# A change to a kernel

A Trainium2 kernel in Tile. Each change is traced through the code before it is run; then its result is given, and at the end why.

## The inputs

From the reference program:

~~~python
kernel_name = 'mk_perceiver_d1_seqx_r2_420c5b'
~~~

The reference program's inputs, by name, type and shape:

~~~text
x: float32 [8, 64, 512]
ctx_1024: float32 [8, 1601, 512]
L0_xattn_Wq: float32 [512, 512]
L0_xattn_Wk: float32 [512, 512]
L0_xattn_Wv: float32 [512, 512]
L0_xattn_gru_wih: float32 [1536, 512]
L0_xattn_gru_whh: float32 [1536, 512]
L0_xattn_gru_bih: float32 [1536]
L0_xattn_gru_bhh: float32 [1536]
L0_xattn_slot_norm_w: float32 [512]
L0_xattn_input_norm_w: float32 [512]
L0_attn_Wqkv: float32 [1536, 512]
L0_attn_bqkv: float32 [1536]
L0_attn_Wo: float32 [512, 512]
L0_attn_bo: float32 [512]
L0_ffn_router_w: float32 [512, 8]
L0_ffn_router_b: float32 [8]
L0_ffn_routed_w1: float32 [8, 512, 256]
L0_ffn_routed_w3: float32 [8, 512, 256]
L0_ffn_routed_w2: float32 [8, 256, 512]
L0_ffn_shared_w1: float32 [2, 512, 256]
L0_ffn_shared_w3: float32 [2, 512, 256]
L0_ffn_shared_w2: float32 [2, 256, 512]
~~~

## The kernel

This version passes the check below.

~~~python
from contextlib import ExitStack
import concourse.bass as bass
import concourse.tile as tile
from concourse import mybir
from concourse.bass import ts
from concourse.masks import make_identity
from concourse._compat import with_exitstack
F32 = mybir.dt.float32
I32 = mybir.dt.int32
AF = mybir.ActivationFunctionType
ALU = mybir.AluOpType
AX = mybir.AxisListType
P = 128
D = 512
DC = D // P
B, S = 8, 64
NPAIR = B * S // P
M = 1601
MT = 12
TAIL = M - MT * P
NMT = MT + 1
ITERS = 3
HEADS, HD = 16, 32
E, E_SH, HF = 8, 2, 256
TOP = 2
DX = D + 2
NB_MOST = 12
NB = (TOP * B * S + E * (P - 1)) // P
RSQRT_SEED = 0x5F3759DF
GROUPS = ((0, 384), (384, 768), (768, 1152), (1152, M))
GW = max(hi - lo for lo, hi in GROUPS)
@with_exitstack
def perceiver_kernel(
    ctx: ExitStack,
    tc: tile.TileContext,
    x, ctxp, wq, wk, wv, wihT, whhT, bih, bhh, snw, inw,
    wqkvT, bqkv, woT, bo,
    rw, rb, w1, w3, w2, sw1, sw3, sw2,
    out,
):
    nc = tc.nc
    const = ctx.enter_context(tc.tile_pool(name="const", bufs=1))
    big = ctx.enter_context(tc.tile_pool(name="big", bufs=1))
    small = ctx.enter_context(tc.tile_pool(name="small", bufs=3))
    ps = ctx.enter_context(tc.tile_pool(name="ps", bufs=4, space=bass.MemoryType.PSUM))
    dram = ctx.enter_context(
        tc.tile_pool(name="dram", bufs=1, space=bass.MemoryType.DRAM)
    )
    phase = ctx.enter_context(ExitStack())
    def phase_pool(name):
        phase.close()
        return phase.enter_context(tc.tile_pool(name=name, bufs=1, reuse_waits="tile"))
    SLOTS = {"w": (7, NPAIR * DX), "nat": (5, 4 * D), "ctxT": (5, 4 * D)}
    def chunk(name, tag="w"):
        bufs, width = SLOTS[tag]
        return big.tile([P, width], F32, tag=tag, name=name, bufs=bufs)
    def chunk3(name, tag="w", a=DC):
        return chunk(name, tag)[:, :2048].rearrange("p (a f) -> p a f", a=a)
    def bank(name, tag="ring"):
        return ps.tile([P, 512], F32, tag=tag, name=name)
    copies = [0]
    def evacuate(dst, src):
        copies[0] += 1
        if copies[0] % 2:
            nc.vector.tensor_copy(dst, src)
        else:
            nc.scalar.copy(dst, src)
    def rsqrt(dst, v, n, name):
        nc.vector.tensor_scalar(
            dst.bitcast(I32), v.bitcast(I32), 1, None, ALU.logical_shift_right
        )
        nc.vector.tensor_scalar(
            dst.bitcast(I32), dst.bitcast(I32), -1.0, float(RSQRT_SEED), ALU.mult, ALU.add
        )
        t = small.tile([P, 2 * NMT], F32, tag="newton", name=f"newton_{name}")[:, :n]
        for _ in range(3):
            nc.vector.tensor_mul(t, dst, dst)
            nc.vector.scalar_tensor_tensor(t, t, -0.5, v, ALU.mult, ALU.mult)
            nc.vector.scalar_tensor_tensor(dst, t, 1.5, dst, ALU.add, ALU.mult)
    ident = const.tile([P, P], F32, name="ident")
    make_identity(nc, ident)
    def transpose4(src, name, rows=P, tag="ring"):
        pt = bank(f"tr_{name}", tag).rearrange("p (c m) -> p c m", c=DC)
        for c in range(DC):
            nc.tensor.transpose(pt[:, c, :rows], src[:rows, ts(c, P)], ident[:rows, :rows])
        return pt[:, :, :rows]
    xall = const.tile([P, NPAIR, D], F32, name="xall")
    def queue(dst, src):
        return tc.keep_in_program_order(nc.sync.dma_start(dst, src))
    def load_w(src, j, name, eng=None, dst=None):
        t = chunk3(name) if dst is None else dst
        issue = eng if eng is queue else eng.dma_start
        issue(t, src[:, ts(j, 512)].rearrange("(c p) f -> p c f", p=P))
        return t
    wq_s, wk_s = chunk3("wq", "nat"), chunk3("wk", "nat")
    for c in range(DC):
        nc.scalar.dma_start(wq_s[:, c, :], wq[ts(c, P), :])
        queue(wk_s[:, c, :], wk[ts(c, P), :])
    snw_s = const.tile([P, DC], F32, name="snw_s")
    inw_s = const.tile([P, DC], F32, name="inw_s")
    with nc.allow_non_contiguous_dma(reason="two short vectors onto partitions"):
        nc.gpsimd.dma_start(snw_s, snw.rearrange("(c p) -> p c", p=P))
        nc.gpsimd.dma_start(inw_s, inw.rearrange("(c p) -> p c", p=P))
    queue(xall, x.rearrange("(t p) d -> p t d", p=P))
    qscale = const.tile([P, DC], F32, name="qscale")
    nc.vector.tensor_scalar_mul(qscale, inw_s, float(D) ** -0.5)
    rw_s = const.tile([P, DC, E], F32, name="rw_s")
    nc.gpsimd.dma_start(rw_s, rw.rearrange("(c p) e -> p c e", p=P))
    wih_s = [chunk3("wih_0"), chunk3("wih_1")]
    wvv = load_w(wv, 0, "wv", queue)
    load_w(wihT, 0, "wih_0", queue, wih_s[0])
    rb_b = const.tile([P, E], F32, name="rb_b")
    nc.gpsimd.dma_start(rb_b, rb.partition_broadcast(P))
    ones = const.tile([P, 1], F32, name="ones")
    nc.gpsimd.memset(ones, 1.0)
    def matmul4(dst, lhsT, rhs, start=True, stop=True):
        for c in range(DC):
            nc.tensor.matmul(
                dst, lhsT=lhsT(c), rhs=rhs(c),
                start=start and c == 0, stop=stop and c == DC - 1,
            )
    pw = [bank(f"pwqk_{dc}") for dc in range(DC)]
    for c in range(DC):
        for dc in range(DC):
            nc.tensor.matmul(
                pw[dc], lhsT=wq_s[:, c, ts(dc, P)], rhs=wk_s[:, c, :],
                start=c == 0, stop=c == DC - 1,
            )
    def layernorm(src, name, n=1):
        mv = small.tile([P, NPAIR, 2], F32, tag="mv", name=f"mv_{name}")
        for i in range(n):
            st = small.tile([P, 6], F32, tag="bnst", name=f"bnst_{name}_{i}")
            nc.vector.bn_stats(st, src[:, i, :])
            nc.vector.bn_aggr(mv[:, i, :], st)
        v = small.tile([P, NPAIR], F32, tag="lnv", name=f"lnv_{name}")[:, :n]
        r = small.tile([P, NPAIR], F32, tag="lnr", name=f"lnr_{name}")[:, :n]
        nc.vector.tensor_scalar_add(v, mv[:, :n, 1], 1e-5)
        rsqrt(r, v, n, f"ln_{name}")
        return mv, r
    def normalised(dst, src, mv, r, i):
        nc.vector.tensor_scalar(
            dst, src, mv[:, i, 0:1], r[:, i : i + 1], ALU.subtract, ALU.mult
        )
    mv0, r0 = layernorm(xall, "in", NPAIR)
    kept = [
        [
            dram.tile([P, DC * (hi - lo)], F32, name=f"kept_{b}_{g}")
            for g, (lo, hi) in enumerate(GROUPS)
        ]
        for b in range(B)
    ]
    rms_of, inv_of = {}, {}
    lead = [(t, it) for t in (0, 2) for it in range(ITERS)]
    trail = [(t, it) for t in (1, 3) for it in range(ITERS)]
    stages = [("X", lead[0]), ("Y", lead[0])]
    for n in range(len(trail)):
        both = trail[n : n + 1] + lead[n + 1 : n + 2]
        stages += [("X", u) for u in both] + [("Y", u) for u in both]
    tiles = {}
    held = {"nat": 0, "tail": 0, "ctxT": 0}
    plan = {"nat": [], "tail": [], "ctxT": []}
    BUFS = {"nat": SLOTS["nat"][0], "tail": 2, "ctxT": SLOTS["ctxT"][0]}
    for pos, (half, (t, it)) in enumerate(stages):
        if half == "Y" or it == 0:
            for k in range(3):
                for j in range(2):
                    plan["nat"].append((pos, ("row", half, t, it, j, k)))
            for j in range(2):
                plan["tail"].append((pos, ("row", half, t, it, j, 3)))
        if half == "X":
            for g in range(len(GROUPS)):
                for j in range(2):
                    plan["ctxT"].append((pos, ("col" if it else "made", half, t, it, j, g)))
    def load(key):
        kind, half, t, it, j, k = key
        b, name = 2 * t + j, f"{2 * t + j}_{k}_{half}{it}"
        if kind == "col":
            lo, hi = GROUPS[k]
            ct = chunk(f"pT_{name}", "ctxT")[:, : DC * (hi - lo)]
            queue(ct, kept[b][k])
            tiles[key] = ct.rearrange("p (c m) -> p c m", c=DC)
        elif k < 3:
            c = chunk(f"pn_{name}", "nat").rearrange("p (a f) -> p a f", a=4)
            src = ctxp[b, : MT * P, :].rearrange("(p i) d -> p i d", i=MT)
            queue(c, src[:, 4 * k : 4 * k + 4, :])
            tiles[key] = c
        else:
            tl = big.tile([P, D], F32, tag="tail", name=f"tail_{name}", bufs=BUFS["tail"])
            queue(tl[:TAIL], ctxp[b, MT * P :, :])
            tiles[key] = tl
    def pump():
        while True:
            ready = [
                (q[0][0], tag) for tag, q in plan.items()
                if q and q[0][1][0] != "made" and held[tag] < BUFS[tag]
            ]
            if not ready:
                return
            tag = min(ready)[1]
            held[tag] += 1
            load(plan[tag].pop(0)[1])
    def done(tag, n=1):
        held[tag] -= n
        pump()
    def row_tile(half, t, it, j, i):
        c = tiles[("row", half, t, it, j, i // 4)]
        return c[:, i % 4, :] if i < MT else c[:TAIL]
    def row_used(i):
        if i % 4 == 3:
            done("nat")
        elif i == MT:
            done("tail")
    def prepare(t):
        ss = small.tile([P, NMT, 2], F32, tag="pss", name=f"pss_{t}", bufs=4)
        nc.gpsimd.memset(ss, 0.0)
        for g, (lo, hi) in enumerate(GROUPS):
            for j in range(2):
                b = 2 * t + j
                key = plan["ctxT"].pop(0)[1]
                assert key == ("made", "X", t, 0, j, g)
                held["ctxT"] += 1
                ct = chunk(f"pT_{b}_{g}_a", "ctxT")[:, : DC * (hi - lo)]
                c3 = ct.rearrange("p (c m) -> p c m", c=DC)
                for i in range(lo // P, (hi + P - 1) // P):
                    src = row_tile("X", t, 0, j, i)
                    k = src.shape[0]
                    junk = work.tile([P, D], F32, tag="junk", name=f"junk_{b}_{i}")
                    nc.scalar.activation(
                        junk[:k], src, AF.Square, accum_out=ss[:k, i, j : j + 1]
                    )
                    evacuate(
                        c3[:, :, i * P - lo : i * P - lo + k],
                        transpose4(src, f"p_{b}_{i}", k, "gate"),
                    )
                    row_used(i)
                nc.gpsimd.dma_start(kept[b][g], ct)
                tiles[key] = c3
            yield g
        v = small.tile([P, NMT, 2], F32, tag="pv", name=f"pv_{t}", bufs=2)
        nc.vector.tensor_scalar(v, ss, 1.0 / D, 1e-6, ALU.mult, ALU.add)
        ri = const.tile([P, NMT, 2], F32, name=f"inv_{t}")
        flat = "p i j -> p (i j)"
        rsqrt(ri.rearrange(flat), v.rearrange(flat), 2 * NMT, f"p_{t}")
        rms = const.tile([P, NMT, 2], F32, name=f"rms_{t}")
        nc.vector.tensor_mul(rms, v, ri)
        inv_of[t], rms_of[t] = ri, rms
    bq_t = const.tile([P, 3 * HEADS], F32, name="bq_t")
    b_i = const.tile([P, 3 * D], F32, name="b_i")
    b_hn = const.tile([P, D], F32, name="b_hn")
    nc.gpsimd.dma_start(b_i, bih.partition_broadcast(P))
    nc.gpsimd.dma_start(b_hn, bhh[2 * D :].partition_broadcast(P))
    work = phase_pool("slot_work")
    held["nat"] = 2
    pump()
    load_w(wihT, 1, "wih_1", queue, wih_s[1])
    wih_2 = []
    for c, tag in enumerate(("r", "z", "sT", "quT")):
        w = work.tile([P, D], F32, tag=tag, name=f"wih_2_{c}", bufs=1 if c < 2 else 2)
        queue(w, wihT[ts(c, P), 2 * D :])
        wih_2.append(w)
    wqk = chunk3("wqk")
    for dc in range(DC):
        if dc % 2:
            nc.vector.tensor_scalar_mul(wqk[:, dc, :], pw[dc], snw_s[:, dc : dc + 1])
        else:
            nc.scalar.mul(wqk[:, dc, :], pw[dc], snw_s[:, dc : dc + 1])
    b_h = work.tile([P, NMT * P], F32, tag="wide", name="b_h", bufs=3)[:, : 2 * D]
    nc.gpsimd.dma_start(b_h, bhh[: 2 * D].partition_broadcast(P))
    nc.vector.tensor_add(b_i[:, : 2 * D], b_i[:, : 2 * D], b_h)
    slots_of, sT_of = {}, {}
    def attend(t, it, first=lambda g: None):
        n = f"{t}_{it}"
        slots = slots_of[t]
        sT = work.tile([P, DC, P], F32, tag="sT", name=f"sT_{n}", bufs=2)
        nc.vector.tensor_copy(sT, transpose4(slots, f"s_{n}"))
        sT_of[t] = sT
        ss = small.tile([P, 1], F32, tag="sss", name=f"sss_{n}")
        junk = work.tile([P, D], F32, tag="junk", name=f"junk_{n}")
        nc.scalar.activation(junk, slots, AF.Square, accum_out=ss)
        nc.vector.tensor_scalar(ss, ss, 1.0 / D, 1e-6, ALU.mult, ALU.add)
        ri = small.tile([P, 1], F32, tag="sri", name=f"sri_{n}")
        pq = bank(f"pq_{n}")
        matmul4(pq, lambda c: sT[:, c, :], lambda c: wqk[:, c, :])
        q = work.tile([P, D], F32, tag="nat", name=f"q_{n}", bufs=2)
        nc.scalar.copy(q, pq)
        rsqrt(ri, ss, 1, f"s_{n}")
        qT = work.tile([P, DC, P], F32, tag="quT", name=f"qT_{n}", bufs=2)
        nc.vector.tensor_mul(
            qT, transpose4(q, f"q_{n}"), qscale.unsqueeze(2).to_broadcast([P, DC, P])
        )
        raw = work.tile([P, NMT * P], F32, tag="wide", name=f"raw_{n}", bufs=3)
        for g, (lo, hi) in enumerate(GROUPS):
            first(g)
            sc = bank(f"sc_{n}_{g}")[:, : hi - lo]
            cols = [tiles[("col" if it else "made", "X", t, it, j, g)] for j in range(2)]
            for c in range(DC):
                for j in range(2):
                    nc.tensor.matmul(
                        sc[j * S : (j + 1) * S, :],
                        lhsT=qT[:, c, ts(j, S)], rhs=cols[j][:, c, :],
                        start=c == 0, stop=c == DC - 1,
                    )
            done("ctxT", 2)
            nc.scalar.mul(raw[:, lo:hi], sc, ri)
        e = work.tile([P, NMT * P], F32, tag="wide", name=f"e_{n}", bufs=3)
        mx = small.tile([P, 2 * NMT], F32, tag="mx", name=f"mx_{n}")
        sm = small.tile([P, 2 * NMT], F32, tag="sm", name=f"sm_{n}")
        inv = inv_of[t].rearrange("p i j -> p (i j)")
        rms = rms_of[t].rearrange("p i j -> p (i j)")
        part = work.tile([P, P], F32, tag="part", name=f"part_{n}", bufs=2)
        for lo in range(0, NMT, 4):
            hi = min(lo + 4, NMT)
            k = P if lo < MT else TAIL
            pt = bank(f"tr_e_{n}_{lo}")[:k, : (hi - lo) * P]
            for i in range(lo, hi):
                nc.tensor.transpose(pt[:, ts(i - lo, P)], raw[:, i * P : i * P + k], ident)
            r, w = slice(2 * lo, 2 * hi), 2 * (hi - lo)
            def rows3(v):
                return v.rearrange("p (r k) -> p r k", k=S)
            def wide(v):
                return v[:k, r].unsqueeze(2).to_broadcast([k, w, S])
            ee = rows3(e[:k, lo * P : hi * P])
            mxr, smr = mx[:k, r], sm[:k, r]
            nc.vector.reduce_max(mxr, rows3(pt), axis=AX.X)
            nc.vector.tensor_sub(ee, rows3(pt), wide(mx))
            nc.vector.tensor_mul(ee, ee, wide(inv))
            nc.scalar.activation(ee, ee, AF.Exp)
            nc.vector.reduce_sum(smr, ee, axis=AX.X)
            nc.vector.reciprocal(smr, smr)
            nc.vector.tensor_mul(smr, smr, inv[:k, r])
            nc.vector.tensor_mul(ee, ee, wide(sm))
            prod = raw[:k, lo * P : hi * P]
            nc.gpsimd.tensor_mul(rows3(prod), ee, wide(rms))
            if hi - lo > 1:
                nc.gpsimd.tensor_add(prod[:, : 2 * P], prod[:, : 2 * P], prod[:, 2 * P :])
                one = part if lo == 0 else prod[:, :P]
                nc.gpsimd.tensor_add(one, prod[:, :P], prod[:, P : 2 * P])
            if lo:
                nc.gpsimd.tensor_add(part[:k], part[:k], prod[:, :P])
        return e.rearrange("p (i k) -> p i k", k=P), part
    def recur(t, it):
        n = f"{t}_{it}"
        banks = [bank(f"{g}_{n}", "gate") for g in ("pr", "pz", "phn", "pxn")]
        for j, pg in enumerate(banks[:3]):
            matmul4(
                pg, lambda c: sT_of[t][:, c, :], lambda c: whh_s[j][:, c, :], stop=j == 2
            )
        return banks
    def update(t, it, att, banks=None):
        n = f"{t}_{it}"
        e, part = att
        slots = slots_of[t]
        H = D // 2
        pu, rs = bank(f"pu_{n}"), bank(f"rs_{n}")
        for i in range(NMT):
            k = P if i < MT else TAIL
            for j in range(2):
                nc.tensor.matmul(
                    pu[j * S : (j + 1) * S, :],
                    lhsT=e[:k, i, ts(j, S)], rhs=row_tile("Y", t, it, j, i),
                    start=i == 0, stop=i == MT,
                )
                row_used(i)
        tc.keep_in_program_order(
            nc.tensor.matmul(rs[:, :1], lhsT=part, rhs=ones, start=True, stop=True)
        )
        pr, pz, phn, pxn = banks or recur(t, it)
        cs = small.tile([P, 1], F32, tag="cs", name=f"cs_{n}")
        nc.vector.tensor_scalar_add(cs, rs[:, :1], 1e-6)
        nc.vector.reciprocal(cs, cs)
        upd = work.tile([P, D], F32, tag="nat", name=f"upd_{n}", bufs=2)
        nc.vector.tensor_scalar_mul(upd[:, :H], pu[:, :H], cs)
        nc.scalar.mul(upd[:, H:], pu[:, H:], cs)
        uT = work.tile([P, DC, P], F32, tag="quT", name=f"uT_{n}", bufs=2)
        nc.vector.tensor_copy(uT, transpose4(upd, f"u_{n}"))
        for j, pg in enumerate((pr, pz, pxn)):
            matmul4(
                pg, lambda c: uT[:, c, :], lambda c: wvi[j][:, c, :], start=j == 2
            )
        r = work.tile([P, D], F32, tag="r", name=f"r_{n}")
        z = work.tile([P, D], F32, tag="z", name=f"z_{n}")
        new = work.tile([P, D], F32, tag="slots", name=f"slots_{t}_{it + 1}", bufs=4)
        nc.vector.tensor_add(new, phn, b_hn)
        nc.vector.tensor_add(r, pr, b_i[:, :D])
        nc.scalar.activation(r, r, AF.Tanh, scale=0.5)
        nc.vector.tensor_add(z, pz, b_i[:, D : 2 * D])
        nc.scalar.activation(z, z, AF.Tanh, scale=0.5)
        nc.vector.scalar_tensor_tensor(new, r, 1.0, new, ALU.add, ALU.mult)
        nc.vector.scalar_tensor_tensor(r, new, 0.5, pxn, ALU.mult, ALU.add)
        nc.vector.tensor_add(r, r, b_i[:, 2 * D :])
        nc.scalar.activation(r, r, AF.Tanh)
        nc.vector.tensor_sub(new, slots, r)
        nc.vector.scalar_tensor_tensor(new, z, 1.0, new, ALU.add, ALU.mult)
        nc.vector.scalar_tensor_tensor(new, new, 0.5, r, ALU.mult, ALU.add)
        slots_of[t] = new
        if it == ITERS - 1:
            add = nc.vector if (t, it) == trail[-1] else nc.gpsimd
            add.tensor_add(xall[:, t, :], xall[:, t, :], new)
    wvi = [chunk3(f"wvi_{j}") for j in range(3)]
    whh_s = []
    def fold_values(j):
        for dc in range(DC):
            pw = bank(f"pwvi_{j}_{dc}")
            matmul4(
                pw, lambda c: wvv[:, c, ts(dc, P)],
                lambda c: wih_s[j][:, c, :] if j < 2 else wih_2[c],
            )
            nc.scalar.mul(wvi[j][:, dc, :], pw, inw_s[:, dc : dc + 1])
    def start_group(g):
        if g % 2:
            return
        for n in (g, g + 1):
            next(columns)
            if g == 0:
                fold_values(n)
        if g == 0:
            whh_s.extend(load_w(whhT, j, f"whh_{j}", queue) for j in range(2))
        if g:
            for _ in columns:
                pass
    att = {}
    for pos, (half, (t, it)) in enumerate(stages[:-1]):
        if pos == 1:
            fold_values(2)
            whh_s.append(load_w(whhT, 2, "whh_2", queue))
        if half == "Y":
            update(t, it, att.pop(t))
            continue
        if it == 0:
            slots_of[t] = work.tile([P, D], F32, tag="slots", name=f"slots_{t}_0", bufs=4)
            normalised(slots_of[t], xall[:, t, :], mv0, r0, t)
            columns = prepare(t)
            if pos == 0:
                done("nat", 2)
                att[t] = attend(t, it, start_group)
                continue
            for _ in columns:
                pass
        att[t] = attend(t, it)
    NI = 8
    A = 4
    scale = float(HD) ** -0.5
    bq_n = work.tile([P, DX], F32, tag="junk", name="bq_n")[: 3 * HEADS, :P]
    bq_n = bq_n.rearrange("n (q c) -> n q c", q=4)
    for q in range(4):
        queue(bq_n[:, q, :], bqkv.rearrange("(n c) -> n c", c=HD))
    wqkv_s = [
        load_w(wqkvT, j, f"wqkv_{j}", queue, chunk3(f"wqkv_{j}", "ctxT")) for j in range(3)
    ]
    wo_s = load_w(woT, 0, "wo", queue, chunk3("wo", "ctxT"))
    pb = bank("tr_bq")
    nc.tensor.transpose(
        pb[:, : 3 * HEADS], bq_n.rearrange("n q c -> n (q c)"), ident[: 3 * HEADS, : 3 * HEADS]
    )
    nc.vector.tensor_copy(bq_t, pb[:, : 3 * HEADS])
    heads_of, vn_of, psc_of, po_of = {}, {}, {}, {}
    def attn_qkv(t, mv, r, i, tag):
        hx = work.tile([P, D], F32, tag="nat", name=f"ha_{t}", bufs=2)
        normalised(hx, xall[:, t, :], mv, r, i)
        hT = work.tile([P, DC, P], F32, tag="quT", name=f"haT_{t}", bufs=2)
        nc.scalar.copy(hT, transpose4(hx, f"ha_{t}"))
        heads = chunk(f"heads_{t}", tag)
        tr = []
        for j in range(3):
            pp = bank(f"pqkv_{t}_{j}")
            matmul4(pp, lambda c: hT[:, c, :], lambda c: wqkv_s[j][:, c, :])
            blk = work.tile([P, D], F32, tag="slots", name=f"qkvT_{t}_{j}", bufs=4)
            nc.vector.transpose(blk, pp)
            re = heads[:, ts(j, D)].rearrange("p (i g a) -> p i g a", i=NI, a=A)
            bias = bq_t[:, ts(j, HEADS)].unsqueeze(2).unsqueeze(3)
            nc.gpsimd.tensor_add(
                re.rearrange("p i g a -> p g i a"),
                blk.rearrange("p (g i a) -> p g i a", g=HEADS, a=A),
                bias.to_broadcast([P, HEADS, NI, A]),
            )
            tr.append(re.rearrange("p i g a -> p i (g a)"))
        pv = bank(f"pv_{t}").rearrange("p (i c) -> p i c", i=4)
        for ip in range(4):
            nc.tensor.transpose(
                pv[:, ip, :], tr[2][:, 2 * ip : 2 * ip + 2, :].rearrange("p i s -> p (i s)"),
                ident,
            )
        if t % 2 == 0:
            wide = work.tile([P, NMT * P], F32, tag="wide", name=f"vn_{t}", bufs=3)
            vn_of[t], vn_of[t + 1] = (
                wide[:, ts(h, D)].rearrange("p (i c) -> p i c", i=4) for h in range(2)
            )
        nc.scalar.copy(vn_of[t], pv)
        heads_of[t] = tr
    def attn_scores(tp):
        psc = [
            bank(f"psc_{tp}_{q}", "gate").rearrange("p (i t) -> p i t", t=64) for q in range(4)
        ]
        for h in range(2):
            qT, kT, _ = heads_of[2 * tp + h]
            for i in range(NI):
                for q in range(4):
                    r = slice(q * 32, (q + 1) * 32)
                    nc.tensor.matmul(
                        psc[q][h * 64 : h * 64 + 64, i, :],
                        lhsT=qT[r, i, :], rhs=kT[r, i, :], start=True, stop=True,
                    )
        psc_of[tp] = psc
    def attn_softmax(tp):
        psc = psc_of[tp]
        po = po_of[tp] = [
            bank(f"po_{tp}_{par}").rearrange("p (h s) -> p h s", h=2) for par in range(2)
        ]
        for q in range(4):
            mx = small.tile([P, NI], F32, tag="amx", name=f"amx_{tp}_{q}", bufs=2)
            nc.vector.reduce_max(mx, psc[q], axis=AX.X)
            e = work.tile([P, NI, 64], F32, tag="sT", name=f"ae_{tp}_{q}", bufs=2)
            nc.vector.tensor_sub(e, psc[q], mx.unsqueeze(2).to_broadcast([P, NI, 64]))
            nc.scalar.activation(e, e, AF.Exp, scale=scale)
            sm = small.tile([P, NI], F32, tag="asm", name=f"asm_{tp}_{q}", bufs=2)
            nc.vector.reduce_sum(sm, e, axis=AX.X)
            nc.vector.reciprocal(sm, sm)
            nc.vector.tensor_mul(e, e, sm.unsqueeze(2).to_broadcast([P, NI, 64]))
            pt = bank(f"pat_{tp}_{q}").rearrange("p (i s) -> p i s", i=4)
            for ip in range(4):
                nc.tensor.transpose(
                    pt[:, ip, :],
                    e[:, 2 * ip : 2 * ip + 2, :].rearrange("p i s -> p (i s)"),
                    ident,
                )
            eT = work.tile([P, 4, P], F32, tag="nat", name=f"aeT_{tp}_{q}", bufs=2)
            nc.scalar.copy(eT, pt)
            for ip in range(4):
                for h in range(2):
                    for par in range(2):
                        r = slice(par * 64, par * 64 + 64)
                        nc.tensor.matmul(
                            po[par][q * 32 : q * 32 + 32, h, ts(ip, 64)],
                            lhsT=vn_of[2 * tp + h][r, ip, ts(q, 32)],
                            rhs=eT[r, ip, ts(h, 64)],
                            start=True, stop=True,
                        )
    def attn_out(tp):
        po = po_of[tp]
        for h in range(2):
            t = 2 * tp + h
            oT = work.tile([P, HEADS, 4, 2, A], F32, tag="slots", name=f"oT_{t}", bufs=4)
            for par in range(2):
                copy = (nc.vector.tensor_copy, nc.scalar.copy)[par]
                copy(
                    oT[:, :, :, par, :].rearrange("p g i a -> p i g a"),
                    po[par][:, h, :].rearrange("p (i g a) -> p i g a", i=4, a=A),
                )
            on = work.tile([P, D], F32, tag="nat", name=f"on_{t}", bufs=2)
            nc.vector.transpose(on, oT.rearrange("p g i r a -> p (g i r a)"))
            onT = work.tile([P, DC, P], F32, tag="quT", name=f"onT_{t}", bufs=2)
            nc.scalar.copy(onT, transpose4(on, f"on_{t}"))
            pp = bank(f"pwo_{t}")
            matmul4(pp, lambda c: onT[:, c, :], lambda c: wo_s[:, c, :])
            nc.vector.tensor_add(xall[:, t, :], pp, xall[:, t, :])
    NT = NPAIR * P
    HC = HF // P
    lg = const.tile([P, NPAIR, E], F32, name="lg")
    def load_expert(n, tags, wa, wb, wc, behind=lambda inst: inst):
        up = chunk3(f"up_{n}", tags[0])
        behind(queue(up[:, :, :HF], wa.rearrange("(c p) f -> p c f", p=P)))
        queue(up[:, :, HF:], wb.rearrange("(c p) f -> p c f", p=P))
        dn = chunk(f"dn_{n}", tags[1])[:, : HC * D].rearrange("p (c f) -> p c f", c=HC)
        queue(dn, wc.rearrange("(c p) f -> p c f", p=P))
        return up, dn
    def ffn_norm(tp):
        mv, r = layernorm(xall[:, 2 * tp : 2 * tp + 2, :], f"ffn_{tp}", 2)
        for h in range(2):
            t = 2 * tp + h
            normalised(rows_h[:, t, :D], xall[:, t, :], mv, r, h)
            nc.scalar.copy(hT[:, :, ts(t, P)], transpose4(rows_h[:, t, :D], f"hf_{t}"))
            nc.gpsimd.tensor_copy(rows_of[1][:, t, :D], rows_h[:, t, :D])
        for h in range(2):
            t = 2 * tp + h
            pl = bank(f"pl_{t}")
            matmul4(pl[:, :E], lambda c: hT[:, c, ts(t, P)], lambda c: rw_s[:, c, :])
            nc.vector.tensor_add(lg[:, t, :], pl[:, :E], rb_b)
    def gated(dst, th, pa, pb):
        nc.scalar.activation(th, pa, AF.Tanh, scale=0.5)
        nc.vector.scalar_tensor_tensor(th, th, 1.0, pa, ALU.add, ALU.mult)
        nc.vector.scalar_tensor_tensor(dst, th, 0.5, pb, ALU.mult, ALU.mult)
    def shared_up(e, tp, tags):
        up = shared[e][0]
        n = f"s{e}_{tp}"
        cols = ts(tp, 2 * P)
        g = chunk(f"g_{n}", tags[1])[:, :D] if tags[1] in SLOTS else work.tile(
            [P, D], F32, tag=tags[1], name=f"g_{n}", bufs=3
        )
        g = g.rearrange("p (c m) -> p c m", c=HC)
        for hc in range(HC):
            pab = bank(f"pab_{n}_{hc}")
            pa, pb = pab[:, : 2 * P], pab[:, 2 * P :]
            matmul4(pa, lambda c: up[:, c, ts(hc, P)], lambda c: hT[:, c, cols])
            matmul4(pb, lambda c: up[:, c, ts(HC + hc, P)], lambda c: hT[:, c, cols])
            th = work.tile([P, D], F32, tag=tags[0], name=f"th_{n}_{hc}")[:, : 2 * P]
            gated(g[:, hc, :], th, pa, pb)
        return g
    def shared_down(e, tp, g, at=lambda add: add()):
        dn = shared[e][1]
        for h in range(2):
            t = 2 * tp + h
            py = bank(f"py_s{e}_{tp}_{h}")
            for hc in range(HC):
                nc.tensor.matmul(
                    py, lhsT=g[:, hc, ts(h, P)], rhs=dn[:, hc, :],
                    start=hc == 0, stop=hc == HC - 1,
                )
            at(lambda t=t, py=py: tc.keep_in_program_order(
                nc.vector.tensor_add(xall[:, t, :], py, xall[:, t, :])
            ))
    mv, r = layernorm(xall[:, :2, :], "att_01", 2)
    attn_qkv(0, mv, r, 0, "w")
    attn_qkv(1, mv, r, 1, "ctxT")
    update(*trail[-1], att.pop(trail[-1][0]))
    attn_scores(0)
    mv, r = layernorm(xall[:, 2:3, :], "att_2")
    attn_qkv(2, mv, r, 0, "nat")
    bo_b = big.tile([P, D], F32, tag="tail", name="bo_b", bufs=BUFS["tail"])
    queue(bo_b, bo.partition_broadcast(P))
    for t in range(3):
        nc.gpsimd.tensor_add(xall[:, t, :], xall[:, t, :], bo_b)
    xbuf = dram.tile([NB * P, DX], F32, name="xbuf")
    back = dram.tile([TOP * NPAIR * P, D], F32, name="back")
    zeros = work.tile([P, DX], F32, tag="junk", name="zeros")
    nc.gpsimd.memset(zeros, 0.0)
    nc.gpsimd.memset(zeros[:, D : D + 1].bitcast(I32), TOP * NPAIR * P)
    tc.keep_in_program_order(nc.gpsimd.dma_start(
        xbuf.rearrange("(b p) d -> p b d", p=P),
        zeros.unsqueeze(1).to_broadcast([P, NB, DX]),
    ))
    hT = chunk3("hT")
    rows_of = []
    for i in range(TOP):
        rows = chunk(f"rows_{i}")[:, : NPAIR * DX].rearrange("p (t d) -> p t d", d=DX)
        nc.gpsimd.iota(
            rows[:, :, D].bitcast(I32), pattern=[[P, NPAIR]], base=i * NPAIR * P,
            channel_multiplier=1,
        )
        rows_of.append(rows)
    rows_h = rows_of[0]
    shared = [
        load_expert(f"s{e}", ("w", "nat"), sw1[e], sw3[e], sw2[e]) for e in range(E_SH)
    ]
    room = big.tile([P, D], F32, tag="tail", name="room", bufs=BUFS["tail"])
    taken = [0]
    def part_of(*shape):
        n = shape[0] * shape[-1] if len(shape) > 1 else shape[0]
        lo = taken[0]
        taken[0] += n
        v = room[:, lo : lo + n]
        return v.rearrange("p (t e) -> p t e", e=shape[-1]) if len(shape) > 1 else v
    before, every, numbers = part_of(P), part_of(P), part_of(NB)
    rank, base = part_of(NPAIR, E), part_of(NPAIR, E)
    sums = [part_of(E + E) for _ in range(4)]
    nc.gpsimd.memset(room, 0.0)
    nc.gpsimd.memset(before, 1.0)
    nc.gpsimd.affine_select(
        out=before, in_=before, compare_op=ALU.is_ge, fill=0.0, base=-1,
        pattern=[[1, P]], channel_multiplier=-1,
    )
    nc.gpsimd.memset(every, 1.0)
    for n in range(NB):
        nc.gpsimd.memset(numbers[:, n : n + 1], float(n))
    for e in range(E):
        nc.gpsimd.memset(rank[:, :, e : e + 1], float(E - e))
    attn_softmax(0)
    mv, r = layernorm(xall[:, 3:4, :], "att_3")
    attn_qkv(3, mv, r, 0, "nat")
    nc.gpsimd.tensor_add(xall[:, 3, :], xall[:, 3, :], bo_b)
    attn_scores(1)
    attn_out(0)
    attn_softmax(1)
    ffn_norm(0)
    attn_out(1)
    g_00 = shared_up(0, 0, ("z", "nat"))
    ffn_norm(1)
    work = phase_pool("ffn_work")
    def const_tile(shape, name, dtype=F32):
        return work.tile(shape, dtype, tag=name, name=name)
    def e_tile(name):
        return const_tile([P, NPAIR, E], name)
    def row(name, dtype=F32):
        return const_tile([P, NPAIR], name, dtype)
    def wide(v):
        return v.unsqueeze(2).to_broadcast([P, NPAIR, E])
    hot, top = [], []
    left = lg
    for i in range(TOP):
        m = row(f"top{i}")
        nc.vector.reduce_max(m, left, axis=AX.X)
        o = e_tile(f"hot{i}")
        nc.vector.tensor_tensor(o, left, wide(m), ALU.is_equal)
        nc.vector.tensor_mul(o, o, rank)
        first = row(f"first{i}")
        nc.vector.reduce_max(first, o, axis=AX.X)
        nc.vector.tensor_tensor(o, o, wide(first), ALU.is_equal)
        hot.append(o)
        top.append(m)
        if i == 0:
            left = e_tile("left")
            nc.vector.scalar_tensor_tensor(left, o, -3.0e38, lg, ALU.mult, ALU.add)
    picked = e_tile("picked")
    nc.vector.tensor_add(picked, hot[0], hot[1])
    sums_00 = []
    shared_down(0, 0, g_00, sums_00.append)
    pc = bank("counts")
    flat = "p t e -> p (t e)"
    nc.tensor.matmul(
        pc[:, : NPAIR * E], lhsT=before, rhs=picked.rearrange(flat), start=True, stop=True
    )
    nc.tensor.matmul(
        pc[:, NPAIR * E : 2 * NPAIR * E], lhsT=every, rhs=picked.rearrange(flat),
        start=True, stop=True,
    )
    tot = e_tile("tot")
    nc.vector.tensor_copy(tot.rearrange(flat), pc[:, NPAIR * E : 2 * NPAIR * E])
    for t in range(1, NPAIR):
        nc.vector.tensor_add(base[:, t, :], base[:, t - 1, :], tot[:, t - 1, :])
    count = const_tile([P, E], "count")
    nc.vector.tensor_add(count, base[:, NPAIR - 1, :], tot[:, NPAIR - 1, :])
    blocks = sums[0][:, E:]
    nc.vector.tensor_scalar(blocks, count, 0.0, None, ALU.is_gt)
    for n in range(1, NT // P):
        nc.vector.scalar_tensor_tensor(
            blocks, count, float(n * P), blocks, ALU.is_gt, ALU.add
        )
    for i, shift in enumerate((1, 2, 4)):
        nc.vector.tensor_add(
            sums[i + 1][:, E:], sums[i][:, E:], sums[i][:, E - shift : 2 * E - shift]
        )
    end, begin = sums[3][:, E:], sums[3][:, E - 1 : 2 * E - 1]
    owner = const_tile([P, NB, E], "owner")
    nc.vector.tensor_tensor(
        owner, end.unsqueeze(1).to_broadcast([P, NB, E]),
        numbers.unsqueeze(2).to_broadcast([P, NB, E]), ALU.is_le,
    )
    own = const_tile([P, NB], "own")
    nc.vector.reduce_sum(own, owner, axis=AX.X)
    nc.vector.tensor_scalar(own, own, float(E - 1), None, ALU.min)
    own_i = const_tile([P, NB], "own_i", I32)
    nc.vector.tensor_copy(own_i, own)
    used = const_tile([P, 1], "used", I32)
    nc.vector.tensor_copy(used, end[:, E - 1 :])
    nc.vector.tensor_add(base.rearrange(flat), base.rearrange(flat), pc[:, : NPAIR * E])
    nc.vector.scalar_tensor_tensor(
        base, begin.unsqueeze(1).to_broadcast([P, NPAIR, E]), float(P), base,
        ALU.mult, ALU.add,
    )
    place = []
    for i in range(TOP):
        nc.vector.tensor_mul(hot[i], hot[i], base)
        at = row(f"at{i}")
        nc.vector.reduce_sum(at, hot[i], axis=AX.X)
        at_i = row(f"place{i}", I32)
        nc.vector.tensor_copy(at_i, at)
        place.append(at_i)
    g1, g2 = (rows[:, :, D + 1] for rows in rows_of)
    nc.vector.tensor_sub(g2, top[1], top[0])
    nc.scalar.activation(g2, g2, AF.Exp)
    nc.vector.tensor_scalar_add(g1, g2, 1.0)
    nc.vector.reciprocal(g1, g1)
    nc.vector.tensor_mul(g2, g2, g1)
    sent = []
    for t in range(NPAIR):
        for i in range(TOP):
            at = bass.IndirectOffsetOnAxis(ap=place[i][:, t : t + 1], axis=0)
            s = nc.gpsimd.indirect_dma_start(
                out=xbuf[:], out_offset=at, in_=rows_of[i][:, t, :], in_offset=None
            )
            if sent:
                tc.declare_no_dep(s.ins, group="sent", reason="rows of distinct places")
            tc.add_to_no_dep_group("sent", s.ins)
            sent.append(s)
    def behind(inst, those, reason="rows of the blocks"):
        for s in those:
            tc.add_manual_dep(
                inst.ins, s.ins.name,
                mybir.DependencyInfo(
                    mybir.DependencyClass.Sync, mybir.DependencyReason.DATA
                ),
                reason=reason,
            )
    def behind_sent(inst):
        behind(inst, sent)
    for add in sums_00:
        add()
    def block_up(n):
        xb = work.tile([P, DX], F32, tag="xb", name=f"xb_{n}", bufs=6)
        behind_sent(nc.gpsimd.dma_start(xb, xbuf[ts(n, P), :]))
        e = nc.sync.value_load(own_i[0:1, n : n + 1], min_val=0, max_val=E - 1)
        up, dn = load_expert(
            f"b{n}", ("ctxT", ("nat", "w")[n % 2]), *(w[bass.ds(e, 1)].rearrange("o d f -> (o d) f") for w in (w1, w3, w2)),
            *([behind_sent] if n == 1 else []),
        )
        xT = work.tile([P, DC, P], F32, tag="xT", name=f"xT_{n}", bufs=3)
        evacuate(xT, transpose4(xb[:, :D], f"xb_{n}"))
        pab = bank(f"pab_{n}", "gate")
        matmul4(pab, lambda c: xT[:, c, :], lambda c: up[:, c, :])
        th = work.tile([P, HF], F32, tag="thb", name=f"th_{n}", bufs=2)
        g = work.tile([P, HF], F32, tag="gb", name=f"g_{n}", bufs=2)
        gated(g, th, pab[:, :HF], pab[:, HF:])
        return xb, g, dn
    def block_down(n, xb, g, dn):
        pt = bank(f"tr_g_{n}")[:, :HF].rearrange("p (c m) -> p c m", c=HC)
        for c in range(HC):
            nc.tensor.transpose(pt[:, c, :], g[:, ts(c, P)], ident)
        gT = work.tile([P, HC, P], F32, tag="gT", name=f"gT_{n}", bufs=2)
        nc.vector.tensor_copy(gT, pt)
        py = bank(f"py_{n}", "gate")
        for c in range(HC):
            nc.tensor.matmul(
                py, lhsT=gT[:, c, :], rhs=dn[:, c, :], start=c == 0, stop=c == HC - 1
            )
        y = work.tile([P, D], F32, tag="y", name=f"y_{n}", bufs=3)
        nc.scalar.mul(y, py, xb[:, D + 1 :])
        s = nc.gpsimd.indirect_dma_start(
            out=back[:], in_=y, in_offset=None,
            out_offset=bass.IndirectOffsetOnAxis(ap=xb[:, D : D + 1].bitcast(I32), axis=0),
            bounds_check=TOP * NPAIR * P - 1, oob_is_err=False,
        )
        if n < NB_MOST:
            if returned:
                tc.declare_no_dep(s.ins, group="returned", reason="rows of distinct places")
            tc.add_to_no_dep_group("returned", s.ins)
            returned.append(s)
    returned = []
    later = []
    for e, tp in ((0, 1), (1, 0), (1, 1)):
        later.append((e, tp, shared_up(e, tp, ("th", "g"))))
        if e == 0:
            shared_down(*later.pop())
    def run_blocks(lo, hi):
        up_next = block_up(lo)
        for n in range(lo, hi):
            now = up_next
            if n + 1 < hi:
                up_next = block_up(n + 1)
            block_down(n, *now)
    run_blocks(0, 4)
    _, (total,) = nc.values_load_multi_w_load_instructions(
        used[0:1, 0:1], min_val=E, max_val=NB, bass_reorder=False
    )
    run_blocks(4, NB_MOST)
    with tc.If(total > NB_MOST):
        run_blocks(NB_MOST, NB)
    for part in later:
        shared_down(*part)
    for t in (1, 0, 3, 2):
        y2 = chunk(f"back_{t}", "ctxT")[:, : TOP * D].rearrange("p (i d) -> p i d", i=TOP)
        behind(
            queue(y2, back.rearrange("(i t p) d -> p t i d", t=NPAIR, p=P)[:, t]),
            returned, "results of the blocks",
        )
        parts = [y2[:, 0, :]]
        if t % 2:
            parts.append(y2[:, 1, :])
        else:
            nc.gpsimd.tensor_add(y2[:, 0, :], y2[:, 0, :], y2[:, 1, :])
        for y in parts:
            tc.keep_in_program_order(
                nc.vector.tensor_add(xall[:, t, :], xall[:, t, :], y)
            )
        nc.scalar.dma_start(out[ts(t, P), :], xall[:, t, :])
def kernel(**inputs):
    import numpy as np
    import concourse.bacc as bacc
    from concourse.bass_utils import run_bass_kernel_spmd as run
    given = {k: np.asarray(v) for k, v in inputs.items()}
    xa = {k[len("L0_xattn_"):]: v for k, v in given.items() if k.startswith("L0_xattn_")}
    at = {k[len("L0_attn_"):]: v for k, v in given.items() if k.startswith("L0_attn_")}
    ff = {k[len("L0_ffn_"):]: v for k, v in given.items() if k.startswith("L0_ffn_")}
    def by_kind(w):
        return np.moveaxis(w.reshape(HEADS, 3, HD, -1), 1, 0).reshape(w.shape)
    arrays = {
        "x": given["x"].reshape(B * S, D),
        "ctxp": given["ctx_1024"],
        "wq": xa["Wq"], "wk": xa["Wk"], "wv": xa["Wv"],
        "wihT": xa["gru_wih"].T, "whhT": xa["gru_whh"].T,
        "bih": xa["gru_bih"], "bhh": xa["gru_bhh"],
        "snw": xa["slot_norm_w"], "inw": xa["input_norm_w"],
        "wqkvT": by_kind(at["Wqkv"]).T, "bqkv": by_kind(at["bqkv"]),
        "woT": at["Wo"].T, "bo": at["bo"],
        "rw": ff["router_w"], "rb": ff["router_b"],
        "w1": ff["routed_w1"], "w3": ff["routed_w3"], "w2": ff["routed_w2"],
        "sw1": ff["shared_w1"], "sw3": ff["shared_w3"], "sw2": ff["shared_w2"],
    }
    arrays = {k: np.ascontiguousarray(v) for k, v in arrays.items()}
    nc = bacc.Bacc("TRN2", target_bir_lowering=False, num_devices=1)
    args = [
        nc.dram_tensor(f"in_{k}", v.shape, mybir.dt.from_np(v.dtype), kind="ExternalInput").ap()
        for k, v in arrays.items()
    ]
    out = nc.dram_tensor("out", (B * S, D), F32, kind="ExternalOutput").ap()
    with tile.TileContext(nc) as tc:
        perceiver_kernel(tc, *args, out)
    r = run(nc, [{f"in_{k}": v for k, v in arrays.items()}], core_ids=[0])
    return np.asarray(r.results[0]["out"]).reshape(B, S, D)
~~~

## The check

Each version is built for the chip and then run in the instruction-level simulator with its race detector on. The run must end, and the outputs must be finite and agree with the reference within bounds. A version can fail by a data race, a semaphore race, a deadlock, NaN or inf, wrong values, a read of memory that it has not written, or a refusal by the build. The simulator fills memory that was never written with NaN and refuses most reads of bytes that still belong to an earlier tile. Tile gives a tile its slot at its first write; tiles of one tag take their slots in the order in which the code first writes them, while other ready work may be reordered; a deadlock over slots is found when the kernel is built.

## Change 1, to the kernel above

~~~diff
--- before.py
+++ after.py
@@ -152,10 +152,10 @@
     rms_of, inv_of = {}, {}
     lead = [(t, it) for t in (0, 2) for it in range(ITERS)]
     trail = [(t, it) for t in (1, 3) for it in range(ITERS)]
-    stages = [("X", lead[0]), ("Y", lead[0])]
-    for n in range(len(trail)):
-        both = trail[n : n + 1] + lead[n + 1 : n + 2]
-        stages += [("X", u) for u in both] + [("Y", u) for u in both]
+    stages = [("X", lead[0]), ("X", trail[0]), ("Y", lead[0])]
+    for n in range(1, len(lead)):
+        stages += [("X", lead[n]), ("Y", trail[n - 1]), ("X", trail[n]), ("Y", lead[n])]
+    stages.append(("Y", trail[-1]))
     tiles = {}
     held = {"nat": 0, "tail": 0, "ctxT": 0}
     plan = {"nat": [], "tail": [], "ctxT": []}
@@ -230,7 +230,7 @@
                     )
                     evacuate(
                         c3[:, :, i * P - lo : i * P - lo + k],
-                        transpose4(src, f"p_{b}_{i}", k, "gate"),
+                        transpose4(src, f"p_{b}_{i}", k, "ring" if t else "gate"),
                     )
                     row_used(i)
                 nc.gpsimd.dma_start(kept[b][g], ct)
@@ -268,7 +268,7 @@
     nc.gpsimd.dma_start(b_h, bhh[: 2 * D].partition_broadcast(P))
     nc.vector.tensor_add(b_i[:, : 2 * D], b_i[:, : 2 * D], b_h)
     slots_of, sT_of = {}, {}
-    def attend(t, it, first=lambda g: None):
+    def attend(t, it, first=lambda g: None, behind_q=lambda: None):
         n = f"{t}_{it}"
         slots = slots_of[t]
         sT = work.tile([P, DC, P], F32, tag="sT", name=f"sT_{n}", bufs=2)
@@ -281,6 +281,7 @@
         ri = small.tile([P, 1], F32, tag="sri", name=f"sri_{n}")
         pq = bank(f"pq_{n}")
         matmul4(pq, lambda c: sT[:, c, :], lambda c: wqk[:, c, :])
+        behind_q()
         q = work.tile([P, D], F32, tag="nat", name=f"q_{n}", bufs=2)
         nc.scalar.copy(q, pq)
         rsqrt(ri, ss, 1, f"s_{n}")
@@ -338,12 +339,14 @@
             if lo:
                 nc.gpsimd.tensor_add(part[:k], part[:k], prod[:, :P])
         return e.rearrange("p (i k) -> p i k", k=P), part
-    def recur(t, it):
+    def recur(t, it, js=(0, 1, 2), banks=None):
         n = f"{t}_{it}"
-        banks = [bank(f"{g}_{n}", "gate") for g in ("pr", "pz", "phn", "pxn")]
-        for j, pg in enumerate(banks[:3]):
+        if banks is None:
+            banks = [bank(f"{g}_{n}", "gate") for g in ("pr", "pz", "phn", "pxn")]
+        for j in js:
             matmul4(
-                pg, lambda c: sT_of[t][:, c, :], lambda c: whh_s[j][:, c, :], stop=j == 2
+                banks[j], lambda c: sT_of[t][:, c, :], lambda c: whh_s[j][:, c, :],
+                stop=j == 2,
             )
         return banks
     def update(t, it, att, banks=None):
@@ -418,13 +421,13 @@
         if g:
             for _ in columns:
                 pass
-    att = {}
+    att, begun = {}, {}
     for pos, (half, (t, it)) in enumerate(stages[:-1]):
         if pos == 1:
             fold_values(2)
             whh_s.append(load_w(whhT, 2, "whh_2", queue))
         if half == "Y":
-            update(t, it, att.pop(t))
+            update(t, it, att.pop(t), begun.pop((t, it), None))
             continue
         if it == 0:
             slots_of[t] = work.tile([P, D], F32, tag="slots", name=f"slots_{t}_0", bufs=4)
@@ -436,7 +439,12 @@
                 continue
             for _ in columns:
                 pass
-        att[t] = attend(t, it)
+        other = stages[pos + 1][1]
+        behind_q = lambda: None
+        if it:
+            begun[other] = recur(*other, (0, 2))
+            behind_q = lambda: recur(*other, (1,), begun[other])
+        att[t] = attend(t, it, behind_q=behind_q)
     NI = 8
     A = 4
     scale = float(HD) ** -0.5
~~~

### Trace

1. The diff, hunk by hunk.
 - `stages`: reorders halves and thereby `plan` for tags "nat" and "tail".
 - `prepare`: the transpose bank's tag becomes `"ring" if t else "gate"`.
 - `attend`: gains `behind_q`, called after the `pq` matmuls.
 - `recur`: takes `js` and `banks`; touches gate banks pr, pz, phn, pxn.
 - main loop: adds `begun`, passes it to `update`, and computes `other = stages[pos + 1][1]`.

2. Stage order by hand. `lead` is (0,0),(0,1),(0,2),(2,0),(2,1),(2,2), and `trail` is the same with t=1,3. The new list: pos 0 X(0,0), 1 X(1,0), 2 Y(0,0), 3 X(0,1), 4 Y(1,0), 5 X(1,1), 6 Y(0,1), 7 X(0,2), 8 Y(1,1), 9 X(1,2), 10 Y(0,2), 11 X(2,0), 12 Y(1,2), 13 X(3,0), 14 Y(2,0), and so on to 22 Y(2,2), 23 Y(3,2). `stages[:-1]` drops Y(3,2), which `update(*trail[-1], ...)` issues later. Each unit has its X before its Y and its Y before its next X. The dataflow order stands.

3. Does `begun` match the right update? At pos 3, `other` is (1,0), and pos 4 pops it. At pos 5 it is (0,1), popped at pos 6. At pos 9 it is (0,2), popped at pos 10. At pos 11 and 13 `it` is 0, so nothing is begun, and pos 12 and 14 receive None and fall to `banks or recur(t, it)`. At pos 21, X(3,2), `other` is (2,2), popped at pos 22. The final update has no third begun argument and calls `recur` itself. The lambda is called inside `attend` before `other` changes. Closed.

4. Accumulation in the split `recur`. pr gets four matmuls with start at c=0 and stop False; `update` adds with `start=j == 2`, False for pr and pz. phn starts and stops alone, and pxn starts in `update`. The four are separate banks, and the Trainium skill's PSUM page says first_mm clears the bits of its own bank only, so the interleaved ring matmuls leave the partial sums alone. First writes on "gate" run pr, phn, pz, pxn: four banks of four, with no other gate tile between begin and update. Closed.

5. Is sT still alive for the early `recur`? Tag "sT" has bufs=2. At pos 3 the live sT_1_0 is read for j=0,2 and, after sT_0_1 is written, for j=1. sT_0_1 takes the slot of sT_0_0, whose last reader is at pos 2. At pos 5 sT_1_1 takes the slot of sT_1_0, finished at pos 3. At pos 1 sT_1_0 needs the slot of `wih_2_2`, read by `fold_values(2)`, which is written at the start of pos 1, before `attend`. The quT piece goes likewise, and "r" and "z" are first rewritten at pos 2. This closes.

6. Other tags. "wide" has three slots: b_h, raw_0_0, e_0_0, then raw_1_0 on b_h's and e_1_0 on raw_0_0's; for raw_0_1, raw_1_0's slot is free again after X(1,0) and e_0_0's after Y(0,0). "part" has two for two live attentions. "w": wv, wih_0, wih_1, wqk, wvi_0, wvi_1 and whh_0 fill seven; whh_1 and wvi_2 follow the wih tiles, whh_2 follows wv after fold 2. No trouble.

7. Row and column plan. The plan is built from the same `stages` list as is consumed; at pos 1 the head of `plan["ctxT"]` is ("made","X",1,0,0,0), as `prepare` asserts. After pos 0, `held["ctxT"]` is 8 made minus 8 done = 0. Python-level keys resolve.

8. The retagged bank. At pos 1, `for _ in columns: pass` runs all of `prepare(1)` before `attend(1, 0)`. It makes ctxT tiles in the order g0j0, g0j1, g1j0, g1j1, g2j0, g2j1, g3j0, g3j1: eight tiles, against `"ctxT": (5, 4 * D)`, five slots. `held` counts this only in Python and does not limit `prepare`. Can the sixth get a slot? A slot is freed when all accessors of an earlier tile are done; for g0j0 these are the evacuations, the `kept` DMA, and the score matmul `rhs=cols[j][:, c, :]` in `attend(1, 0)`. So g2j1 waits on `sc_1_0_0`.

9. What must run before `sc_1_0_0`? In `attend`: `transpose4(slots, f"s_{n}")` with default tag "ring", then `bank(f"pq_{n}")`, then `transpose4(q, ...)`, then `bank(f"sc_{n}_{g}")`. All are ring tiles, written in the code after all of `prepare(1)`. First writes within a tag keep code order.

10. Count the ring tiles of `prepare(1)` that cannot leave. g2 covers 768..1152, i=6,7,8; g3 covers 1152..1601, i=9..12. For g2j1 there are 3 banks, for g3j0 4, for g3j1 4: 11 tiles. Each is freed only by `evacuate(c3[...], ...)`, and the first evacuation of g2j1 is the first write that needs the sixth ctxT slot. Ring has four banks: i=6,7,8 of g2j1 and i=9 of g3j0 fill them. The other 7, and behind them tr_s_1_0, never get a bank.

11. Does something break the loop? With tag "gate", the stuck transposes would occupy gate banks while tr_s, pq, tr_q and sc proceed on ring; the score matmuls then free g0's two slots. Step 10's reordering freedom depends on two distinct tags. With t=1 both sides are on ring, so no reordering of ready work reaches sc. The `kept` DMA does not help, because the score matmul remains an accessor of g0j0. At pos 0 the case differs: t=0 stays on gate, and `start_group` makes only four tiles at a time.

12. The same holds for `prepare(2)` at pos 11 and `prepare(3)` at pos 13, but pos 1 comes first.

13. Forecast. The early gate accumulation closes by steps 3 to 5. The cycle is: ring bank waits on evacuation of g2j1, evacuation waits on a ctxT slot, the slot waits on `sc_1_0_0`, which waits on a ring bank. It exists on every schedule, so the build should report a slot deadlock before anything runs.

Verdict before the run: it deadlocks (chance of passing: 4 in 100).

### Result

The version deadlocked.

~~~text
DeadlockException: Deadlock detected!
Tile pT_3_2_a_849 (needed by I-857, InstTensorCopy from kernel.py::67) is waiting for a slot of tag 'ctxT' of pool 'big' (bufs=5); all of that tag's slots are held by pT_2_0_a_713, pT_2_1_a_765, pT_2_2_a_821, pT_3_0_a_739, pT_3_1_a_793.
Tile tr_p_2_10_888 (needed by I-889, InstMatmult from kernel.py::85) is waiting for a slot of tag 'ring' of pool 'ps' (bufs=4); all of that tag's slots are held by tr_p_2_9_880, tr_p_3_6_852, tr_p_3_7_860, tr_p_3_8_870.
Tile pn_1_1_Y0_902 (needed by I-903, InstDMACopy from kernel.py::89) is waiting for a slot of tag 'nat' of pool 'big' (bufs=5); all of that tag's slots are held by pn_0_0_Y0_802, pn_0_1_Y0_866, pn_1_0_Y0_838, pn_2_2_X0_567, pn_3_2_X0_774.
If the tiles on a line above must be live at the same time, raise bufs= for their tag or give some of them another tag.
  line 902, in kernel: with tile.TileContext(nc) as tc:
~~~

## Trying a fix

Steps 8 to 11 found this. `pT_3_2_a_849` is the sixth ctxT tile, g2j1 of `prepare(1)`; `tr_p_2_9_880` and `tr_p_3_6_852` to `tr_p_3_8_870` are the four ring holders. Only the retagging line puts them there, so it goes back to "gate".

~~~diff
--- before.py
+++ after.py
@@ -231,5 +231,5 @@
                     evacuate(
                         c3[:, :, i * P - lo : i * P - lo + k],
-                        transpose4(src, f"p_{b}_{i}", k, "ring" if t else "gate"),
+                        transpose4(src, f"p_{b}_{i}", k, "gate"),
                     )
                     row_used(i)
~~~

Blocked transposes of `prepare(1)` now hold gate banks, so the ring tiles up to `sc_1_0_0` can run and free the first ctxT slot. The same holds for t=2 and t=3. The new risk is a gate bank held by an early `recur`, but each begun set is consumed by the next stage and none is open across a `prepare`. The reordered row loads and the two sT slots also count out, so passing is likely. Chance of passing: 88 in 100.

The patched version passed the check.

The run confirms that the retag alone was the fault and that the new stage order and the split `recur` pass the check; the patched version was not run on a chip. The patch cures the fault. It gives up only the ring banks for the transposes of `prepare` at t = 1, 2 and 3. At t = 1, 2 and 3 the code of `prepare` still writes eight "ctxT" tiles over five slots ahead of the first score matmul, so it still relies on the two tags being distinct.

## Why change 1 failed

The rule that decides the case comes from the stated check: tiles of one tag are first written in the order in which the code writes them, and readiness does not lift that. Before the change, `prepare` overran "ctxT" just the same, but its stuck transposes waited on "gate", so the score banks on "ring" could be written first and free the slots.

On a chip. The build stops while the instructions are being ordered, so no program exists and nothing reaches a chip.

The trace in hindsight. Steps 8 to 11 decided it and hold, and step 11 named the protection that the change removed. The "nat" wait in the message was not traced; it looks like a consequence, since the blocked evacuations keep row tiles in use. The failed build did not show the split `recur` at work. The patched version, with the split and the new stage order in place, passed, which agrees with steps 2 to 6. Step 12, the same cycle for the later `prepare` calls, was never seen by itself: the build stopped at the first one, and the patched line covers all of them.

To carry over. When a producer's PSUM banks move to the tag used by the consumer that frees its SBUF slots, count the tiles written before that consumer against both tags' slots. If the producer overruns its SBUF tag and its stuck banks fill the shared tag, the consumer can never be reached.
